# A change to a kernel

A Trainium2 kernel in raw Bass. Each change is traced through the code before it is run; then its result is given, and at the end why.

## The inputs

From the reference program:

~~~python
kernel_name = 'mk_flamingo_gated_d2_seqx_r8_036ee3'
~~~

The reference program's inputs, by name, type and shape:

~~~text
x: float32 [4, 512, 128]
ctx_1024: float32 [4, 154, 128]
itok_BxSx64_0_2047: int32 [4, 512, 64]
g_xattn: float32 [2]
g_ffn: float32 [2]
L0_xattn_W_q: float32 [128, 128]
L0_xattn_W_kv_down: float32 [128, 128]
L0_xattn_W_kv_up: float32 [256, 128]
L0_xattn_W_out: float32 [128, 128]
L0_ffn_ln_gamma: float32 [128]
L0_ffn_ln_beta: float32 [128]
L0_ffn_router_w: float32 [8, 128]
L0_ffn_gate_up_w: float32 [8, 768, 128]
L0_ffn_down_w: float32 [8, 128, 384]
L0_ffn_shared_gate_up_w: float32 [256, 128]
L0_ffn_shared_down_w: float32 [128, 128]
L1_xattn_Wqkv: float32 [384, 128]
L1_xattn_Wout: float32 [128, 128]
L1_xattn_b_out: float32 [128]
L1_xattn_Wgate: float32 [128, 128]
L1_xattn_b_gate: float32 [128]
L1_xattn_gamma: float32 [128]
L1_xattn_beta: float32 [128]
L1_ffn_gate_w: float32 [128, 8]
L1_ffn_gate_b: float32 [8]
L1_ffn_w1: float32 [8, 128, 512]
L1_ffn_b1: float32 [8, 512]
L1_ffn_w2: float32 [8, 512, 128]
L1_ffn_b2: float32 [8, 128]
~~~

## The kernel

This version passes the check below. Parts that the changes do not touch are left out, as marked.

~~~python
import concourse.bass as bass
from concourse import mybir
from contextlib import ExitStack
import numpy as np
fp32, bf16, fp16, i32 = mybir.dt.float32, mybir.dt.bfloat16, mybir.dt.float16, mybir.dt.int32
ALU = mybir.AluOpType
ACT = mybir.ActivationFunctionType
AX = mybir.AxisListType
P = 128
D = 128
B, LQ, NK = 4, 512, 154
T = B * LQ // P
TB = LQ // P
# ... lines 14 to 18 left out
E = 8
# ... lines 20 to 22 left out
T0 = (2 * T + E - 1 + 3) // 4 * 4
# ... lines 24 to 36 left out
WQ0, WDOWN, WUPK, WUPV, WOUT0, WQ1, WK1, WV1, WOUT1, WGATE, SG, SU, SD, SMALL, EXP0 = range(15)
B1C, G0C, BE0C, G1C, BE1C, RTC = 0, E * F1, E * F1 + 1, E * F1 + 2, E * F1 + 3, E * F1 + 4
B2C = RTC + E
NBLK = EXP0 + 9 * E
NWMISC = 24
class Ring:
    def __init__(self, slots, full, free):
        self.slots, self.full, self.free, self.made, self.used = slots, full, free, 0, 0
    def next_free(self, pe):
        n = len(self.slots)
        if self.made >= n:
            pe.wait_ge(self.free, self.made - n + 1)
        self.made += 1
        return self.slots[(self.made - 1) % n]
    def next_full(self, eng):
        self.used += 1
        eng.wait_ge(self.full, self.used)
        return self.slots[(self.used - 1) % len(self.slots)]
class Chain:
    def __init__(self, eng, step):
        self.eng, self.step, self.count, self.last = eng, step, {}, None
    def do(self, ins, sem=None):
        sem = self.step if sem is None else sem
        k = id(sem)
        self.count[k] = self.count.get(k, 0) + 1
        ins.then_inc(sem, 1)
        self.last = (sem, self.count[k])
    def own(self):
        self.eng.wait_ge(*self.last)
def build(nc, ins, out, stop=4):
    ctx = ExitStack()
    with ctx:
# ... lines 69 to 73 left out
        at = {}
        def sem(name):
            if name not in sems:
                sems[name] = ctx.enter_context(nc.semaphore("s_" + name))
            return sems[name]
        X = sb("X", [P, T, D])
        XN = sb("XN", [P, T, D])
        NT = sb("NT", [P, B, LQ])
        NWB = sb("NWB", [P, 27 * P])
# ... lines 83 to 86 left out
        OT = NWB[:, 2048:2560]
        ZG = NWB[:, 2560:3072]
        MX = NWB[:, 3072:3136].rearrange("p (t h) -> p t h", t=TB)
        LG = NWB[:, 3136:3264].rearrange("p (t e) -> p t e", t=T)
        YT = NWB[:, 0:E * CAP]
        WT = sb("WT", [P, NBLK, P])
        W1 = WT[:, EXP0:EXP0 + E * F1, :].rearrange("p (e k) n -> p e (k n)", e=E)
        W2 = WT[:, EXP0 + E * F1:EXP0 + 2 * E * F1, :].rearrange("p (e k) n -> p e k n", e=E)
        WR = WT[:, WDOWN:WDOWN + 2, :]
        QSB = sb("QSB", [P, 4096])
        QS = QSB[:, :].bitcast(bf16).rearrange("p (i j q) -> p i j q", i=2, j=H // 2)
        KS = sb("KS", [P, 2, H // 2, B * NP], bf16)
        V = sb("V", [P, 2, B, P])
        VR = sb("VR", [P, 2, B, 4 * HD])
        VS = sb("VS", [P, 5, 4, 64])
        LBB = sb("LBB", [P, 4096])
        LB = LBB[:, :].bitcast(fp16).rearrange("p (s q) -> p s q", s=4)
        BIAS = sb("BIAS", [P, 2, LQ])
        BG = sb("BG", [P, 10240])
        ONEH = BG[:, 0:4096].bitcast(bf16).rearrange("p (g b q) -> p g b q", b=NLO, q=GQ)
        CNT = BG[:, 4096:9216].bitcast(bf16).rearrange("p (g c) -> p g c", c=NHI * GQ)
        PM = BG[:, 0:8192].rearrange("p (h q) -> p h q", h=H)
        PR = BG[:, 8192:10240].rearrange("p (g q) -> p g q", g=4)
        HB = BG[:, 0:4096].rearrange("p (s q) -> p s q", s=8)
        RT = BG[:, 4096:4096 + 5 * T * E].rearrange("p (r t e) -> p r t e", r=5, t=T)
        EIF = BG[0:1, 4736:4736 + T0 * E].rearrange("p (i e) -> p i e", e=E)
# ... lines 113 to 119 stand in the diff
        IDX = NT[:, 0:2, :].rearrange("p b q -> p (b q)").bitcast(i32)
        IDW = NT[:, 2:4, :].rearrange("p b q -> p (b q)").bitcast(i32)
        CTX = QSB[:, 0:1024].rearrange("p (m b d) -> p m b d", m=2, b=B)
        CTN = QSB[:, 1024:2048].rearrange("p (m b d) -> p m b d", m=2, b=B)
        CXT = QSB[:, 2048:2048 + B * NP]
        CLT = QSB[:, 2048 + B * NP:2048 + 2 * B * NP]
        PRT = sb("PRT", [P, 3, B * NP], bf16)
        TF = sb("TF", [P, 2, B * NP])
        COS = sb("COS", [P, LQ])
        SIN = sb("SIN", [P, LQ])
        ID32 = sb("ID32", [P, P])
        ID16 = sb("ID16", [P, P], fp16)
        IDB = sb("IDB", [P, P], bf16)
        TRI = sb("TRI", [P, P], bf16)
        ONB = sb("ONB", [P, P], bf16)
        ONF = sb("ONF", [1, P])
        KEY = sb("KEY", [P, T, E])
        ROW = sb("ROW", [2, P])
        GBR = sb("GBR", [1, E])
        GW = sb("GW", [P, E])
        TG = sb("TG", [P, 4])
        ST = sb("ST", [P, 8, 6])
        MV = sb("MV", [P, 8, 2])
        RS = sb("RS", [P, 8])
        EPT = sb("EPT", [P, 8])
        NHF = sb("NHF", [P, 8])
        MS = sb("MS", [H, LQ], bf16)
        IX = sb("IX", [P, 2, T], i32)
# ... lines 148 to 154 left out
        R1 = sb("R1", [P, 4, T])
        MK = sb("MK", [P, T, E], bf16)
        WC = sb("WC", [P, 2, T])
        A = ctx.enter_context(nc.psum_tensor("A", [P, 4, 512], fp32))
        S = [pb(f"PS{i}") for i in range(2)]
        R = [pb(f"PR{i}") for i in range(2)]
        rS = Ring([s[:, :] for s in S], sem("S_full"), sem("S_free"))
        rR = Ring([r[:, :] for r in R], sem("R_full"), sem("R_free"))
# ... lines 163 to 204 left out
        def _(pe):
            mm, tr = nc.tensor.matmul, nc.tensor.transpose
            pe.wait_ge(sem("idb"), 16)
            pe.wait_ge(sem("digits"), 2)
            for i in range(2):
                z = rR.next_free(pe).bitcast(bf16)
# ... lines 211 to 213 left out
            def weights(groups, first):
                for g, (lo, hi) in enumerate(groups, first):
                    r = rR if g in DVE_W else rS
                    z = r.next_free(pe)
# ... lines 218 to 225 left out
            def transposed(src, nbanks=2):
                for i in range(2):
                    z = rR.next_free(pe)
# ... lines 229 to 234 left out
            def project(lhsT, src):
                for i in range(2):
                    z = rR.next_free(pe)
                    mm(z[:, 0:2 * NP], lhsT, src[:, 2 * NP * i:2 * NP * i + 2 * NP], start=True, stop=True).then_inc(rR.full, 1)
            def values(src, wv):
                z = rR.next_free(pe)
                for b in range(B):
                    last = mm(z[:, P * b:P * b + P], src[:, NP * b:NP * b + P], wv, start=True, stop=True)
                last.then_inc(rR.full, 1)
                z = rR.next_free(pe)
                for j in range(4):
                    for b in range(B):
                        last = mm(z[32 * j:32 * j + 32, P * b:P * b + P], src[:, NP * b + P:NP * b + NP], wv, start=True, stop=True)
# ... lines 248 to 252 left out
            project(WT[:, WDOWN, :], CXT)
            evacuated()
            project(WT[:, WUPK, :], CLT)
            values(CLT, WT[:, WUPV, :])
# ... lines 257 to 260 left out
            for i in range(2):
                for w in (WT[:, WK1, :], WR[:, 1, :]):
                    z = rR.next_free(pe)
                    mm(z[:, 0:2 * NP], w, CXT[:, 2 * NP * i:2 * NP * i + 2 * NP], start=True, stop=True).then_inc(rR.full, 1)
            values(CXT, WT[:, WV1, :])
# ... lines 266 to 270 left out
            for ch in range(1024 // NCH):
                pe.wait_ge(sem("onehot"), ch + 1)
                for i in range(2 * NCH // 64):
                    half, q = divmod(i, NCH // 64)
                    r = rR if i % 2 else rS
                    z = r.next_free(pe)
                    p0 = 64 * half
                    for g in range(16):
                        t0 = 64 * q + GQ * g
                        last = mm(z[:, 20 * g:20 * g + 20], ONEH[p0:p0 + 64, t0 // GQ, :, :].rearrange("p b q -> p (b q)"), ONEA[p0:p0 + 64, :, t0:t0 + GQ],
# ... lines 281 to 284 left out
            for b in range(B):
                z0 = rR.next_free(pe)
                for r in range(GQ):
                    sel = IDB[:, r:P:GQ]
                    for a in range(4):
                        last = mm(z0[32 * a:32 * a + 32, P * r:P * r + P], sel, CNT[:, P * b:P * b + P, GQ * a + r], start=True, stop=True)
                last.then_inc(rR.full, 1)
                z1 = rR.next_free(pe)
                for r in range(GQ):
                    sel = IDB[:, r:P:GQ]
                    for a in range(4):
                        last = mm(z1[32 * a:32 * a + 32, P * r:P * r + P], sel, CNT[:, P * b:P * b + P, GQ * 4 + r], start=True, stop=True)
                last.then_inc(rR.full, 1)
            xn = [0]
            def tokens_t(s, b):
                xn[0] += 1
                pe.wait_ge(sem("xn"), xn[0])
                z = rR.next_free(pe)
                for t in range(TB):
                    src = XM[:, t, :] if s == 2 else XN[:, TB * b + t, :]
                    last = tr(z[:, P * t:P * t + P], src, ID32[:, :])
                last.then_inc(rR.full, 1)
                evacuated()
            def q_proj(l, b):
                for w in ((WT[:, WQ0, :],) if l == 0 else (WT[:, WQ1, :], WR[:, 0, :])):
                    z = rR.next_free(pe)
                    mm(z, w, NT[:, b, :], start=True, stop=True).then_inc(rR.full, 1)
# ... lines 312 to 315 left out
            def nat(l, b, i):
# ... lines 317 to 319 left out
                z = rA.next_free(pe)
                qs, ks = QS[:, (l * B + b) % 2, :, P * t:P * t + P], KS[:, l, :, NP * b:NP * b + NK]
                for a in range(2):
                    zz = z[:, a, :].rearrange("p (h n) -> p h n", h=2)
                    if l == 0:
                        q0 = LQ * b + P * t
                        mm(zz[:, :, P:NK], LB[0:NR, 3, q0:q0 + P], twice(ID16[0:NR, 0:NK - P]), start=True, stop=False, skip_group_check=True)
                        mm(zz[:, :, 0:P], LB[:, 2, q0:q0 + P], twice(ID16[:, :]), start=False, stop=False, skip_group_check=True)
                    p0 = 64 * a
                    for h in range(2):
                        last = mm(zz[:, h, 0:NK], qs[p0:p0 + MROW, 2 * g + h, :], ks[p0:p0 + MROW, 2 * g + h, :],
                                  start=(l == 1 and h == 0), stop=(h == 1), skip_group_check=True)
                last.then_inc(rA.full, 1)
            def m_tr(l, b):
                pe.wait_ge(rA.free, rA.made)
                z = rR.next_free(pe)
# ... lines 336 to 339 left out
            def scores(l, b, g):
# ... lines 341 to 345 left out
                for j in range(4):
                    z = rS.next_free(pe)
                    pair = 4 * (g // 2) + j
                    mm(z, ks[:, pair, NP * b:NP * b + P], qs[:, pair, :], start=True, stop=True).then_inc(rS.full, 1)
                    at["exp", l, b, g, j] = rS.made
                z = rS.next_free(pe)
                for j in range(4):
                    pair = 4 * (g // 2) + j
                    last = mm(z[32 * j:32 * j + 32, :], ks[:, pair, NP * b + P:NP * b + NP], qs[:, pair, :], start=True, stop=True)
# ... lines 355 to 357 left out
            def weighted(l, b, g):
# ... lines 359 to 361 left out
                if g % 2 == 0:
                    zo[0] = rR.next_free(pe)
                z = zo[0][64 * (g % 2):64 * (g % 2) + 64, :]
                pe.wait_ge(sem("weighed"), 5 * (4 * i + g + 1))
                for j in range(4):
                    mm(z, VS[:, j, g, :], PM[:, 4 * g + j, :], start=(j == 0), stop=False)
                last = mm(z, VS[:, 4, g, :], PR[:, g, :], start=False, stop=True)
# ... lines 369 to 373 left out
            def divide_in():
                for half in range(2):
                    z = rR.next_free(pe)
                    for t in range(TB):
                        last = tr(z[:, P * t:P * t + P], SGM[:, half, P * t:P * t + P], ID32[:, :])
                    last.then_inc(rR.full, 1)
            def turn():
                evacuated()
                z = rR.next_free(pe)
                for t in range(TB):
                    last = tr(z[:, P * t:P * t + P], O[:, t, :], ID32[:, :])
                last.then_inc(rR.full, 1)
            def out_proj(l):
                evacuated()
                z = rR.next_free(pe)
                for t in range(TB):
                    last = mm(z[:, P * t:P * t + P], OT[:, P * t:P * t + P], WT[:, WOUT0 if l == 0 else WOUT1, :], start=True, stop=(l == 0))
                    if l:
                        last = mm(z[:, P * t:P * t + P], pick(0), ROW[:, :], start=False, stop=True)
                last.then_inc(rR.full, 1)
            def gate(b):
                z = rR.next_free(pe)
                for t in range(TB):
                    last = tr(z[:, P * t:P * t + P], AC[:, t, :], ID32[:, :])
                last.then_inc(rR.full, 1)
                evacuated()
                z = rR.next_free(pe)
                for t in range(TB):
                    mm(z[:, P * t:P * t + P], O[:, t, :], WT[:, WGATE, :], start=True, stop=False)
# ... lines 403 to 408 stand in the diff
                    pe.wait_ge(sem("lb"), 2 * B)
                    evacuated()
                    pe.wait_ge(sem("spread_k"), 16 * 2 * 3 * 2)
                    pe.wait_ge(sem("ones"), 3)
                for b in range(2):
                    tokens_t(2 * l, b)
                    q_proj(l, b)
                for i in range(16):
                    nat(l, 0, i)
                m_tr(l, 0)
                for b in range(B + 1):
                    for g in range(4):
                        if b < B:
                            scores(l, b, g)
                        if b + 1 < B:
                            for i in range(4 * g, 4 * g + 4):
                                nat(l, b + 1, i)
                        if g == 0 and b:
                            evacuated()
                            divide_in()
                        if g == 1 and b:
                            turn()
                            out_proj(l)
                        if b < B and g:
                            weighted(l, b, g - 1)
                        if g == 2:
                            if l and b:
                                evacuated()
                                gate(b - 1)
                            if b + 2 < B:
                                tokens_t(2 * l, b + 2)
                                q_proj(l, b + 2)
                    if b < B:
# ... lines 442 to 458 stand in the diff
                mk = MK[:, :, :]
                mm(z[:, 0:T * E], TRI[:, :], mk.rearrange("p t e -> p (t e)"), start=True, stop=False, skip_group_check=True)
                for t in range(T - 1):
                    n = T - 1 - t
                    last = mm(z[:, E * (t + 1):E * T].rearrange("p (t e) -> p t e", e=E), ONB[:, :], mk[:, t:t + 1, :].broadcast_to([P, n, E]),
                              start=False, stop=(l == 1 and t == T - 2), skip_group_check=True)
                if l == 0:
                    for t in range(T):
                        last = mm(z[:, E * T:E * T + E], ONB[:, :], mk[:, t, :], start=False, stop=(t == T - 1), skip_group_check=True)
                last.then_inc(rR.full, 1)
            def rows_t(k):
                z = rR.next_free(pe)
                for t in range(TB):
                    last = tr(z[:, P * t:P * t + P], RW[:, TB * k + t, :], ID32[:, :])
# ... lines 473 to 481 stand in the diff
                    if b < B:
                        z = rA.next_free(pe)
                        mm(z[:, 0, :], WT[:, SG, :], NT[:, b, :], start=True, stop=True)
                        mm(z[:, 1, :], WT[:, SU, :], NT[:, b, :], start=True, stop=True).then_inc(rA.full, 1)
                    if b:
                        pe.wait_ge(rA.free, base + b)
                        z = rR.next_free(pe)
                        for t in range(TB):
                            last = mm(z[:, P * t:P * t + P], HB[:, 4 + (b - 1) % 2, P * t:P * t + P], WT[:, SD, :], start=True, stop=True)
                        last.then_inc(rR.full, 1)
                pe.wait_ge(sem("experts"), 1)
                regs = [pe.alloc_register(f"expert{i}") for i in range(NREG)]
                blocks = {}
                base = rA.made
                pe.wait_ge(sem("rows_in0_0"), 16)
                rows_t(0)
                for i in range(T0 + 2):
                    if i < T0:
                        if i % NREG == 0:
                            pe.load(regs, EI[0:1, i:i + NREG])
                            for k in range(NREG):
                                blocks[i + k] = pe.snap(regs[k], min_val=EXP0, max_val=EXP0 + 9 * (E - 1))
                        pe.wait_ge(rR.free, at["rows_t", i // TB])
                        xt = XT[:, i // TB % 8, P * (i % TB):P * (i % TB) + P]
                        z = rA.next_free(pe)
                        for k in range(2):
                            w = WT[:, bass.ds(blocks[i] + F0 * k, F0), :].rearrange("p a n -> p (a n)")
                            last = mm(z[:, k, 0:FF0], xt, w, start=True, stop=True)
                        last.then_inc(rA.full, 1)
                        if i % TB == 1 and i // TB + 1 < T0 // TB:
                            if i < TB:
                                pe.wait_ge(sem("rows_in0_1"), 16)
                            rows_t(i // TB + 1)
                    if 1 <= i <= T0:
                        pe.wait_ge(rA.free, base + i)
                        z = rS.next_free(pe)
                        for k in range(F0):
                            last = tr(z[:, P * k:P * k + P], HB[:, (i - 1) % 2, P * k:P * k + P], ID32[:, :])
                        last.then_inc(rS.full, 1)
                        at["hidden_t", i - 1] = rS.made
                    if i >= 2:
                        pe.wait_ge(rS.free, at["hidden_t", i - 2])
                        z = rR.next_free(pe)
                        for k in range(F0):
                            w = WT[:, bass.ds(blocks[i - 2] + (2 * F0 + k), 1), :].rearrange("p a n -> p (a n)")
                            last = mm(z[:, 0:P], HB[:, 2 + i % 2, P * k:P * k + P], w, start=(k == 0), stop=(k == F0 - 1))
                        last.then_inc(rR.full, 1)
# ... lines 529 to 537 stand in the diff
                    pe.wait_ge(sem("rows_in1_%d" % k), 16)
                def down(e):
                    pe.wait_ge(rE.free, 2 * (e + 1))
                    pe.wait_ge(rO.free, 2 * (e + 1))
                    z = rR.next_free(pe)
                    for j in range(F1):
                        last = mm(z[:, 0:CAP], W2[:, e, j, :], HB[:, (e % 2) * 4 + j, 0:CAP], start=(j == 0), stop=(j == F1 - 1))
                    last.then_inc(rR.full, 1)
                    at["down1", e] = (rR.full, rR.made)
                def up(e, js):
                    for j in js:
                        r = rO if j % 2 else rE
                        z = r.next_free(pe)
                        mm(z[:, 0:CAP], W1[:, e, P * j:P * j + P], XTF[:, CAP * e:CAP * e + CAP], start=True, stop=True).then_inc(r.full, 1)
                XTF = XT.rearrange("p g q -> p (g q)")
                rows_t(0)
                for e in range(E + 2):
                    if e < E:
                        pe.wait_ge(rR.free, at["rows_t", xt_upto(e) - 1])
                        up(e, (0, 1))
                    if e + 1 < E:
                        for k in range(xt_upto(e), xt_upto(e + 1)):
                            rows_t(k)
                    if 1 <= e <= E:
                        down(e - 1)
                    if e < E:
                        up(e, (2, 3))
                    if e >= 2:
                        for k in range(yt_upto(e - 3), yt_upto(e - 2)):
                            pe.wait_ge(rR.free, at["down1", e - 2][1])
                            z = rR.next_free(pe)
# ... lines 569 to 576 left out
            attention(1)
# ... lines 578 to 581 left out
        def _(sp):
# ... lines 583 to 610 left out
            w(SMALL, ins["L1_ffn_b1"].rearrange("e (k p) -> (e k) p", p=P), E * F1, B1C)
            for c, n in ((G0C, "L0_ffn_ln_gamma"), (BE0C, "L0_ffn_ln_beta"), (G1C, "L1_xattn_gamma"), (BE1C, "L1_xattn_beta")):
                w(SMALL, ins[n].rearrange("(a n) -> a n", a=1), 1, c)
            w(SMALL, ins["L1_ffn_b2"], E, B2C)
            w(SMALL, ins["L0_ffn_router_w"], E, RTC)
# ... lines 616 to 629 left out
            sp.dma_start(GBR[:, :], ins["L1_ffn_gate_b"].rearrange("(a n) -> a n", a=1)).then_inc(sem("consts"), 16)
            sp.dma_start(GW[:, :], ins["L1_ffn_gate_w"]).then_inc(sem("consts"), 16)
# ... lines 632 to 668 left out
            def expert_rows(l, first):
                sp.wait_ge(sem("scattered"), 16 * 2 * T * (l + 1))
# ... lines 671 to 706 left out
        def _(pool):
# ... lines 708 to 710 left out
            c.do(pool.memset(NW[:, SMALL // 9, SMALL % 9, :], 0.0), sem("small_clear")); c.own()
# ... lines 712 to 715 left out
            c.do(pool.memset(ONF[:, :], 1.0), sem("ones")); c.own()
# ... lines 717 to 723 left out
                for g in range(4):
                    src = NW[:, blk // 9, blk % 9, :].rearrange("p (g j u d) -> p g u j d", g=2, j=4, u=2)[:, g // 2, g % 2]
                    dst = NW[:, 1, 5 + i, 32 * g:32 * g + 32].rearrange("p (j d) -> p j d", j=4)
                    c.do(nc.gpsimd.tensor_copy(dst, src), sem("wout"))
            def rstd(k, n):
                pool.wait_ge(sem("stats"), k)
                c.do(nc.gpsimd.tensor_tensor(RS[:, 0:n], MV[:, 0:n, 1], EPT[:, 0:n], ALU.add))
                c.own()
                c.do(nc.gpsimd.tensor_tensor(RS[:, 0:n], RS[:, 0:n], NHF[:, 0:n], ALU.pow), sem("rstd"))
            rstd(1, 8)
            n = 1
            def stationary(l, b):
                i = l * B + b
                if i:
                    pool.wait_ge(*at["weighted", i - 1])
                else:
                    pool.wait_ge(rR.free, at["values", 0])
                for j in range(4):
                    src = V[:, l, b, :].rearrange("p (g j u d) -> p j g u d", g=2, j=4, u=2)[:, j]
                    dst = VS[:, j, :, HD * j:HD * j + HD].rearrange("p (g u) d -> p g u d", u=2)
                    c.do(nc.gpsimd.tensor_copy(dst, src), sem("vs")); c.own()
                    rows = slice(32 * j, 32 * j + 32)
                    c.do(nc.gpsimd.tensor_copy(VS[rows, 4, :, HD * j:HD * j + HD],
                                               VR[rows, l, b, :].rearrange("p (g d) -> p g d", g=4)), sem("vs")); c.own()
            def rstds(k):
                nonlocal n
# ... lines 750 to 761 stand in the diff
                pool.wait_ge(sem("rows_known"), l + 1)
                pool.wait_ge(sem("cleared"), 16 * 3)
                for t in range(T):
                    for ch in range(2):
                        nc.gpsimd.indirect_dma_start(rows_in[l], bass.IndirectOffsetOnAxis(IX[:, ch, t:t + 1], 0), XN[:, t, :], None,
                                                     bounds_check=ROWS[l] - 1, oob_is_err=False).then_inc(sem("scattered"), 16)
                pool.wait_ge(sem("rows_out"), 16 * (T0 // TB + (T1 // TB if l else 0)))
                for t in range(T):
# ... lines 770 to 783 stand in the diff
            c = Chain(act, sem("act_step"))
            act.wait_ge(sem("consts"), 16 * 13)
            c.do(nc.scalar.activation(TG[:, :], TG[:, :], ACT.Tanh), sem("tanh"))
            for g, (lo, hi) in enumerate(GROUPS):
                if g not in DVE_W:
                    z = rS.next_full(act)
                    c.do(nc.scalar.activation(WT[:, lo:hi, :].rearrange("p k n -> p (k n)"), z[:, 0:(hi - lo) * P], ACT.Copy), rS.free)
            for i in range(16):
                z = rS.next_full(act)
                c.do(nc.scalar.activation(CNT[:, cnt_group(2 * i):cnt_group(2 * i) + 16, :].rearrange("p g c -> p (g c)"),
                                          z[:, 0:16 * NHI * GQ], ACT.Copy), rS.free)
            def exps(l, b, between=None):
                if l * B + b:
                    act.wait_ge(*at["weighted", l * B + b - 1])
                for g in range(4):
                    for j in range(5):
                        z = rS.next_full(act)
                        dst = PM[:, 4 * g + j, :] if j < 4 else PR[:, g, :]
                        c.do(nc.scalar.activation(dst, z, ACT.Exp), rS.free)
                    if g == 3 and between:
                        between()
            for b in range(B):
                exps(0, b)
            if stop <= 1:
                return
            act.wait_ge(sem("lg_ready"), 1)
            c.do(nc.scalar.activation(RT[:, 0], RT[:, 0], ACT.Exp), sem("lg_exp"))
# ... lines 811 to 838 left out
            for e in range(E):
                if e >= 2:
                    act.wait_ge(*at["down1", e - 2])
                for j in range(0, F1, 2):
                    z = rE.next_full(act)
                    c.do(nc.scalar.activation(HB[:, (e % 2) * 4 + j, 0:CAP], z[:, 0:CAP], ACT.Relu,
                                              bias=WT[:, SMALL, B1C + e * F1 + j:B1C + e * F1 + j + 1]), rE.free)
        @block.vector
        def _(dve):
# ... lines 848 to 868 left out
            for g, (lo_, hi_) in enumerate(GROUPS[:5]):
                if g in DVE_W:
                    z = rR.next_full(dve)
                    c.do(v.tensor_copy(WT[:, lo_:hi_, :].rearrange("p k n -> p (k n)"), z[:, 0:(hi_ - lo_) * P]), rR.free)
# ... lines 873 to 920 left out
            for i, blk in enumerate((WQ1, WK1)):
                s4 = WT[:, blk, :].rearrange("p (u e n) -> p u e n", u=2, e=2)
# ... lines 923 to 926 left out
            g1, b1 = WT[:, SMALL, G1C:G1C + 1], WT[:, SMALL, BE1C:BE1C + 1]
# ... lines 928 to 943 left out
            for g, (lo_, hi_) in enumerate(GROUPS):
                if g >= 5 and g in DVE_W:
                    z = rR.next_full(dve)
                    c.do(v.tensor_copy(WT[:, lo_:hi_, :].rearrange("p k n -> p (k n)"), z[:, 0:(hi_ - lo_) * P]), rR.free)
# ... lines 948 to 963 left out
            def norms(s, b):
                if s == 0:
                    dve.wait_ge(sem("x_in%d" % b), 16)
                t0 = TB * b
                twice = s in (1, 2)
                norm(lambda t: XN[:, t0 + t, :], lambda t: X[:, t0 + t, :], TB, None if twice else sem("xn"))
                if twice:
                    dst = (lambda t: XN[:, t0 + t, :]) if s == 1 else (lambda t: XM[:, t, :])
                    norm(dst, lambda t: XN[:, t0 + t, :], TB, sem("xn"))
            def tokens(s, b):
                g = {1: G0C, 2: G1C}.get(s)
                z = rR.next_full(dve)
                if g is None:
                    c.do(v.tensor_copy(NT[:, b, :], z), rR.free)
                else:
                    c.do(v.tensor_scalar(NT[:, b, :], z, WT[:, SMALL, g:g + 1], WT[:, SMALL, g + 1:g + 2], ALU.mult, ALU.add), rR.free)
# ... lines 980 to 1014 left out
                c.do(v.tensor_copy(SGM[:, half, :], z), rR.free)
            def divided():
                for half in range(2):
                    z = rR.next_full(dve)
                    sums = z.rearrange("p (n s j d) -> p n s j d", s=2, j=4, d=HD)[:, :, 1, :, 0]
                    c.do(v.reciprocal(RC[:, half, :, :], sums)); c.own()
                    vals = z.rearrange("p (t u s j d) -> p t u s j d", u=2, s=2, j=4, d=HD)
                    rc = RC[:, half, :, :].rearrange("p (t u) j -> p t u j", u=2)
                    for u in range(2):
                        g = 2 * half + u
                        r4 = rc[:, :, u, :].rearrange("p t (j a) -> p t j a", a=1).broadcast_to([P, TB, 4, HD])
                        c.do(v.tensor_tensor(O[:, :, 32 * g:32 * g + 32].rearrange("p t (j d) -> p t j d", j=4), vals[:, :, u, 0], r4, ALU.mult),
                             rR.free if u else None)
            def turned():
                z = rR.next_full(dve)
                c.do(v.tensor_copy(OT[:, :], z), rR.free)
            def residual(b, z, free, g, last):
                xs = X[:, TB * b:TB * b + TB, :].rearrange("p t d -> p (t d)")
                out_sem = sem("x_out") if last and free is None else free
                c.do(v.scalar_tensor_tensor(xs, z, TG[:, g:g + 1], xs, ALU.mult, ALU.add), out_sem); c.own()
                if last and free is not None:
                    c.do(v.tensor_copy(RS[:, 0:1], RS[:, 0:1]), sem("x_out")); c.own()
            dve.wait_ge(sem("tanh"), 1)
            def attention(l):
                last = stop == 2 * l + 1
                for b in range(2):
# ... lines 1041 to 1046 stand in the diff
                def projected(b):
                    z = rR.next_full(dve)
                    if l == 0:
                        residual(b, z, rR.free, 0, last)
                    else:
                        c.do(v.tensor_copy(AC[:, :, :].rearrange("p t d -> p (t d)"), z), rR.free)
                def gate_in(b):
                    z = rR.next_full(dve)
                    c.do(v.tensor_copy(O[:, :, :].rearrange("p t d -> p (t d)"), z), rR.free)
                    z = rR.next_full(dve)
                    c.do(v.tensor_copy(ZG[:, :], z), rR.free)
                def gated(b):
                    a = AC[:, :, :].rearrange("p t d -> p (t d)")
                    rs = XN[:, TB * b:TB * b + TB, :].rearrange("p t d -> p (t d)")
                    c.do(v.tensor_tensor(a, a, rs, ALU.subtract))
                    dve.wait_ge(sem("gate_tanh"), b + 1)
                    c.do(v.tensor_scalar(ZG[:, :], ZG[:, :], 0.5, 0.5, ALU.mult, ALU.add)); c.own()
                    c.do(v.tensor_tensor(a, a, ZG[:, :], ALU.mult)); c.own()
                    c.do(v.tensor_tensor(a, a, rs, ALU.add)); c.own()
                    residual(b, a, None, 1, last)
                for b in range(B + 1):
                    for g in range(4):
                        if b + 1 < B:
                            for i in range(4 * g, 4 * g + 4):
                                max_unit(i)
                        if b < B:
                            weigh(l, b, g)
                        if g == 0 and b:
                            divided()
                        if g == 1 and b:
                            turned()
                            projected(b - 1)
                        if g == 1 and b + 2 < B:
                            norms(2 * l, b + 2)
                        if g == 2:
                            if b < B:
                                raw(0)
                            if l and b:
                                gate_in(b - 1)
                            if b + 2 < B:
                                tokens(2 * l, b + 2)
# ... lines 1088 to 1097 stand in the diff
                return
            def bc(ap):
                return ap.rearrange("p (t a) -> p t a", a=1).broadcast_to([P, T, E])
            def op(out_, a, b, f, done=None):
                c.do(v.tensor_tensor(out_, a, b, f), done); c.own()
            def one(out_, a, s1, s2, f1, f2=None):
                c.do(v.tensor_scalar(out_, a, s1, s2, f1, f2) if f2 is not None else v.tensor_scalar(out_, a, s1, None, f1)); c.own()
            def red(out_, a, f):
                c.do(v.tensor_reduce(out_, a, AX.X, f)); c.own()
            def top(p, onehot, best, tmp):
                red(best, p, ALU.max)
                op(tmp, p, bc(best), ALU.is_equal)
                op(tmp, tmp, KEY[:, :, :], ALU.mult)
                red(R1[:, 3, :], tmp, ALU.max)
                op(onehot, tmp, bc(R1[:, 3, :]), ALU.is_equal)
            def routing(l):
                p, o1, o2, tmp = RT[:, 0], RT[:, 1], RT[:, 2], RT[:, 3]
                red(R1[:, 0, :], LG[:, :, :], ALU.max)
                op(p, LG[:, :, :], bc(R1[:, 0, :]), ALU.subtract, sem("lg_ready"))
                dve.wait_ge(sem("lg_exp"), 2 * l + 1)
                red(R1[:, 0, :], p, ALU.add)
                c.do(v.reciprocal(R1[:, 0, :], R1[:, 0, :])); c.own()
                op(p, p, bc(R1[:, 0, :]), ALU.mult)
                top(p, o1, R1[:, 1, :], tmp)
                one(tmp, o1, -2.0, None, ALU.mult)
                op(RT[:, 4], p, tmp, ALU.add)
# ... lines 1124 to 1139 left out
                rank = z[:, 0:T * E].rearrange("p (t e) -> p t e", e=E)
                if l == 0:
                    one(NI[:, :], z[:, T * E:T * E + E], float(P - 1), None, ALU.add)
                    one(NI[:, :], NI[:, :], 7, None, ALU.arith_shift_right)
                    one(CS[:, 2, 4:], NI[:, :], 0.0, None, ALU.add)
                    op(CS[:, 0, 4:], CS[:, 2, 4:], CS[:, 2, 3:3 + E], ALU.add)
                    op(CS[:, 1, 4:], CS[:, 0, 4:], CS[:, 0, 2:2 + E], ALU.add)
                    op(CS[:, 0, 4:], CS[:, 1, 4:], CS[:, 1, 0:E], ALU.add)
                    op(EIF, IOT[:, :].rearrange("p (i a) -> p i a", a=1).broadcast_to([1, T0, E]), CS[0:1, 0:1, 4:].broadcast_to([1, T0, E]), ALU.is_ge)
                    red(EIS, EIF, ALU.add)
                    one(EIS, EIS, float(E - 1), 9.0, ALU.min, ALU.mult)
                    c.do(v.tensor_scalar(EI[:, :], EIS, float(EXP0), None, ALU.add), sem("experts"))
                    op(CS[:, 2, 4:], CS[:, 0, 4:], CS[:, 2, 4:], ALU.subtract)
                    one(CS[:, 2, 4:], CS[:, 2, 4:], float(P), -1.0, ALU.mult, ALU.add)
                    c.do(v.tensor_tensor(tmp, rank, CS[:, 2:3, 4:].broadcast_to([P, T, E]), ALU.add), rR.free); c.own()
                else:
                    one(RT[:, 4], rank, CAP + 0.5, float(2 * E * CAP), ALU.is_ge, ALU.mult)
                    one(tmp, KEY[:, :, :], float(-CAP), float(CAP * E - 1), ALU.mult, ALU.add)
                    op(tmp, tmp, RT[:, 4], ALU.add)
                    c.do(v.tensor_tensor(tmp, tmp, rank, ALU.add), rR.free); c.own()
                for ch, o in enumerate((o1, o2)):
                    op(RT[:, 4], o, tmp, ALU.mult)
                    red(R1[:, 3, :], RT[:, 4], ALU.add)
                    c.do(v.tensor_scalar(IX[:, ch, :], R1[:, 3, :], float(ROWS[l]), None, ALU.min), sem("rows_known") if ch else None); c.own()
            def came_back(l, b):
                dve.wait_ge(sem("back%d" % b), 16 * 2 * TB * (l + 1))
                for ch in range(2):
                    for t in range(TB * b, TB * b + TB):
                        done = sem("x_out") if ch and t == TB * b + TB - 1 and stop == 2 * l + 2 else None
# ... lines 1169 to 1186 stand in the diff
                slot = (rA.used - 1) % 2
                dve.wait_ge(sem("silu"), k + 1)
                c.do(v.tensor_tensor(dst, SGM[:, k % 2, 0:w], A[:, 2 * slot + 1, 0:w], ALU.mult), rA.free)
            def rows_t(k, l):
                z = rR.next_full(dve)
                if l == 0:
                    c.do(v.tensor_scalar(XT[:, k % 8, :], z, WT[:, SMALL, G0C:G0C + 1], WT[:, SMALL, BE0C:BE0C + 1], ALU.mult, ALU.add), rR.free)
                else:
                    c.do(v.tensor_copy(XT[:, k, :], z), rR.free)
            def experts0():
                for b in range(B + 1):
                    if b < B:
                        hidden(b, HB[:, 4 + b % 2, :], LQ)
                    if b:
                        residual(b - 1, rR.next_full(dve), rR.free, 2, False)
                rows_t(0, 0)
                for i in range(T0 + 2):
                    if i < T0:
                        if i % TB == 1 and i // TB + 1 < T0 // TB:
                            rows_t(i // TB + 1, 0)
                        if i >= 2:
                            dve.wait_ge(rS.full, at["hidden_t", i - 2])
                        hidden(B + i, HB[:, i % 2, 0:FF0], FF0)
                    if i >= 2:
                        z = rR.next_full(dve)
                        c.do(v.tensor_copy(RW[:, i - 2, :], z[:, 0:P]), rR.free)
            def experts1():
                rows_t(0, 1)
                for e in range(E + 2):
                    for js in ((1,), (3,)):
                        if e < E:
                            for j in js:
                                z = rO.next_full(dve)
                                bb = WT[:, SMALL, B1C + e * F1 + j:B1C + e * F1 + j + 1]
                                c.do(v.tensor_scalar(HB[:, (e % 2) * 4 + j, 0:CAP], z[:, 0:CAP], bb, 0.0, ALU.add, ALU.max), rO.free)
                        if js == (1,):
# ... lines 1223 to 1225 left out
                            if 1 <= e <= E:
                                z = rR.next_full(dve)
                                c.do(v.tensor_scalar(YT[:, CAP * (e - 1):CAP * e], z[:, 0:CAP], WT[:, SMALL, B2C + e - 1:B2C + e], None, ALU.add), rR.free)
# ... lines 1229 to 1235 left out
            attention(1)
# ... lines 1237 to 1240 left out
def _constants():
# ... lines 1242 to 1247 left out
    cos = np.cos(ang.astype(np.float64)).astype(f).T[rows]
    sin = np.sin(ang.astype(np.float64)).astype(f).T[rows]
# ... lines 1250 to 1253 left out
        at = (np.arange(n) + 0.5) * (P / n) - 0.5
        w = np.maximum(0.0, 1.0 - np.abs(at[:, None] - np.arange(P)[None, :]))
        return w / w.sum(1, keepdims=True)
    bias = (resize(LQ) @ small @ resize(NK).T).T
    full = np.zeros((NP, LQ))
    full[:NK] = np.exp(bias)
    full = full.astype(f)
    return {
# ... lines 1262 to 1265 left out
        "c_key": np.broadcast_to(np.arange(E, 0, -1, dtype=f), (P, T, E)).copy(),
# ... lines 1267 to 1284 left out
~~~

## The check

Each version is built for the chip and then run in the instruction-level simulator with its race detector on. The run must end, and the outputs must be finite and agree with the reference within bounds. A version can fail by a data race, a semaphore race, a deadlock, NaN or inf, wrong values, a read of memory that it has not written, or a refusal by the build. The simulator fills memory that was never written with NaN and refuses most reads of bytes that still belong to an earlier tile.

## Change 1, to the kernel above

~~~diff
--- before.py
+++ after.py
@@ -113,7 +113,7 @@
         EIS = BG[0:1, 4736 + T0 * E:4736 + T0 * E + T0]
         RW = BG[:, 5120:10240].rearrange("p (t d) -> p t d", t=T0)
         XT = LBB[:, :].rearrange("p (g q) -> p g q", q=LQ)
-        GA = QSB[:, :].rearrange("p (c t d) -> p c t d", c=2, t=T)
+        GA = BG[:, 0:4096].rearrange("p (c t d) -> p c t d", c=2, t=T)
         ONEA = LBB[:, 0:640].bitcast(bf16).rearrange("p (a q) -> p a q", a=NHI)
         DIG = LBB[:, 1024:2048].bitcast(bf16).rearrange("p (i q) -> p i q", i=2)
         DIGT = LBB[:, 2048:3072].bitcast(bf16).rearrange("p (i q) -> p i q", i=2)
@@ -403,6 +403,14 @@
                     last = mm(z[:, P * t:P * t + P], pick(1), ROW[:, :], start=False, stop=True)
                 last.then_inc(rR.full, 1)
                 at["gate", b] = rR.made
+            def router(l, b):
+                z = rR.next_free(pe)
+                for t in range(TB):
+                    w = WT[:, SMALL, RTC:RTC + E] if l == 0 else GW[:, :]
+                    last = mm(z[:, E * t:E * t + E], NT[:, b, P * t:P * t + P], w, start=True, stop=(l == 0))
+                    if l:
+                        last = mm(z[:, E * t:E * t + E], ONF[:, :], GBR[:, :], start=False, stop=True)
+                last.then_inc(rR.full, 1)
             def attention(l):
                 if l == 0:
                     pe.wait_ge(sem("consts"), 16 * 13)
@@ -442,17 +450,12 @@
                         weighted(l, b, 3)
                     if b + 1 < B:
                         m_tr(l, b + 1)
+                    if b and stop > 2 * l + 1:
+                        tokens_t(2 * l + 1, b - 1)
+                        router(l, b - 1)
             attention(0)
             if stop <= 1:
                 return
-            def router(l, b):
-                z = rR.next_free(pe)
-                for t in range(TB):
-                    w = WT[:, SMALL, RTC:RTC + E] if l == 0 else GW[:, :]
-                    last = mm(z[:, E * t:E * t + E], NT[:, b, P * t:P * t + P], w, start=True, stop=(l == 0))
-                    if l:
-                        last = mm(z[:, E * t:E * t + E], ONF[:, :], GBR[:, :], start=False, stop=True)
-                last.then_inc(rR.full, 1)
             def ranks(l):
                 pe.wait_ge(sem("mask"), l + 1)
                 z = rR.next_free(pe)
@@ -473,9 +476,6 @@
                 last.then_inc(rR.full, 1)
                 at["rows_t", k] = rR.made
             def ffn0():
-                for b in range(B):
-                    tokens_t(1, b)
-                    router(0, b)
                 ranks(0)
                 base = rA.made
                 for b in range(B + 1):
@@ -529,9 +529,6 @@
                         at["down0", i - 2] = rR.made
                 at["ffn0", 0] = (rR.full, rR.made)
             def ffn1():
-                for b in range(B):
-                    tokens_t(3, b)
-                    router(1, b)
                 ranks(1)
                 pe.wait_ge(sem("w12"), 16 * 2 * E)
                 for k in range(2):
@@ -750,12 +747,15 @@
                 for _ in range(k):
                     n += 1
                     rstd(n, TB)
-            def attention(l, k):
+            def attention(l):
+                k, k_next = (1, 2) if l == 0 else (2, 1)
                 rstds(2 * k)
                 stationary(l, 0)
-                for b in range(B):
+                for b in range(B + 1):
                     if b + 2 < B:
                         rstds(k)
+                    if b and stop > 2 * l + 1:
+                        rstds(k_next)
                     if b + 1 < B:
                         stationary(l, b + 1)
             def travel(l):
@@ -770,14 +770,12 @@
                     for ch in range(2):
                         nc.gpsimd.indirect_dma_start(GA[:, ch, t, :], None, rows_out[l], bass.IndirectOffsetOnAxis(IX[:, ch, t:t + 1], 0)
                                                      ).then_inc(sem("back%d" % (t // TB)), 16)
-            attention(0, 1)
+            attention(0)
             if stop > 1:
-                rstds(2 * B)
                 travel(0)
             if stop > 2:
-                attention(1, 2)
+                attention(1)
             if stop > 3:
-                rstds(B)
                 travel(1)
         @block.scalar
         def _(act):
@@ -1041,6 +1039,9 @@
                     norms(2 * l, b)
                     tokens(2 * l, b)
                     q_parts(l, b)
+                for b in range(2, B):
+                    if l:
+                        came_back(0, b)
                 for i in range(16):
                     max_unit(i)
                 m_rows(l, 0)
@@ -1088,10 +1089,16 @@
                                 q_parts(l, b + 2)
                         if g == 3 and l and b:
                             gated(b - 1)
+                        if g == 3 and b and not last:
+                            norms(2 * l + 1, b - 1)
                     if b < B:
                         raw(1)
                     if b + 1 < B:
                         m_rows(l, b + 1)
+                    if b and not last:
+                        tokens(2 * l + 1, b - 1)
+                        z = rR.next_full(dve)
+                        c.do(v.tensor_copy(LG[:, TB * (b - 1):TB * b, :].rearrange("p t e -> p (t e)"), z[:, 0:TB * E]), rR.free)
                 c.own()
             attention(0)
             if stop <= 1:
@@ -1169,18 +1176,12 @@
                         c.do(v.scalar_tensor_tensor(X[:, t, :], GA[:, ch, t, :], WC[:, ch, t:t + 1], X[:, t, :], ALU.mult, ALU.add), done)
                     c.own()
             def ffn(l):
-                for b in range(B):
-                    norms(2 * l + 1, b)
-                    tokens(2 * l + 1, b)
-                    z = rR.next_full(dve)
-                    c.do(v.tensor_copy(LG[:, TB * b:TB * b + TB, :].rearrange("p t e -> p (t e)"), z[:, 0:TB * E]), rR.free)
-                c.own()
                 routing(l)
                 if l == 0:
                     experts0()
                 else:
                     experts1()
-                for b in range(B):
+                for b in range(B if l or stop == 2 else 2):
                     came_back(l, b)
             def hidden(k, dst, w):
                 rA.next_full(dve)
~~~

### Trace

1. The diff in order.
- GA moves from QSB to BG[:, 0:4096].
- PE: `router` moves ahead of `attention`. At the end of each trip with b ≥ 1, `tokens_t(2*l+1, b-1)` and `router(l, b-1)` are issued (ring rR, NT, sem xn).
- PE: the same loops leave `ffn0` and `ffn1`.
- Pool: attention runs B+1 trips with `rstds(k_next)`. The bulk `rstds(2*B)` and `rstds(B)` go.
- DVE: `came_back(0, 2..3)` moves into attention(1). `norms(2*l+1, b-1)` comes at g == 3, and `tokens` plus the LG copy come at the trip end. The `ffn` loop goes, and its `came_back` covers b = 0, 1 for l = 0.

2. GA size. 2·T·D = 2·16·128 = 4096 words, so GA ends exactly where RT begins (4096). EIF (4736) and RW (5120) lie above. HB and half of PM share 0:4096.

3. Does the gather overwrite live HB? Pool issues it after `pool.wait_ge(sem("rows_out"), 16 * (T0 // TB + ...))`, so every row tile has left for DRAM. Each layer-0 RW tile is copied from the rR result of a down matmul, which has already read HB[:, 2 + i % 2]. The transposes of HB[:, 0..1] precede those matmuls, and the shared-expert reads of HB[:, 4..5] come earlier still in PE order. In layer 1 the outgoing rows derive from YT, whose copies follow the down matmuls over all HB slots. The full count closes both cases.

4. Can ACT write PM in layer 1 while `came_back(0, 2)` or `came_back(0, 3)` still reads GA? `exps(1,0)` itself waits only on weighted 3 of layer 0, which was met long ago. Its real gate is `rS.next_full`, which needs `scores(1,0,0)`. On PE, sixteen `nat(1,0,i)` and then `m_tr(1,0)` come first, and `m_tr` has `pe.wait_ge(rA.free, rA.made)`. Those frees come from DVE `max_unit(i)`, which stand after the two `came_back` calls. `came_back` ends each ch loop with `c.own()`, so its reads are complete before any `max_unit` is issued. The chain GA read → rA.free → scores → rS.full → PM write holds for b = 2 and 3. For b = 0, 1 the reads are earlier still.

5. Do `norms`, `tokens` and `q_parts(1, 0..1)` disturb the gathers still in flight? They write XM, XN and NT, and what q_parts makes ends in QS. QS is in QSB, which GA has now left. XM and any q_parts temporaries are also used at g = 1, 2 of trips in which PM and PR are live, so they cannot sensibly lie in BG. The XM definition is left out. XN is the scatter source. `came_back(0,0)` has already waited back0, whose gathers follow rows_out, and expert rows wait for all 16·2·T scatters, so the overwrite is ordered. X of tiles b = 2, 3 is first normed in attention(1) at g = 1 of trips b = 0 and b = 1, after `came_back(0,2..3)`.

6. Do rR productions and consumptions still pair? Trip b = 1 on PE: divide_in (2), turn, out_proj, weighted pair 0, gate (2, layer 1 only), tokens_t(b+2), q_proj, weighted pair 1, m_tr(2), then tokens_t(2l+1, 0), router. DVE takes divided (2), turned, projected, raw(0), gate_in (2), tokens, q_parts, raw(1), m_rows(2), tokens(2l+1, 0), LG copy. The orders agree. In trip b = 0 neither side adds anything. In trip 4 there is no weighted, raw, m_tr or m_rows, and both sides end with the new pair for b = 3. No accumulation in `zo` is open at the new point, because `weighted(l,b,3)` precedes it.

7. Do the xn counts match? Per trip DVE issues norms(2l, b+2) at g = 1, then norms(2l+1, b-1) at g = 3. PE calls tokens_t(2l, b+2) at g = 2 and the other at trip end. Trip 1 gives order 3, then 0', and trips 2, 3 and 4 give only primes. The order and the total of 8 per layer are the same on both.

8. Pool statistics. Layer 0: plain norms need one rstd, norms(1, ·) need two. k, k_next = 1, 2. Layer 1: 2, 1. Start: `rstds(2*k)` for b = 0, 1. Trip 1: rstds(k) for b = 3, rstds(k_next) for 0', then `stationary(l, 2)`. DVE requests them in that order. Trip 4 asks only k_next.

9. Does Pool's earlier blocking make a cycle? In trip 1 Pool waits for statistics that DVE makes at g = 3. DVE must first pass weigh(1, 0..3) and raw(0) of trip 1, needing scores, exps and weighted(1, 0..1). Those need stationary(1), already issued in Pool's trip 0. stationary(2) is needed only from trip 2. `gated` waits gate_tanh, which ACT makes from gate_in at g = 2, and which does not depend on the new norm. PE blocked at the new tokens_t has already issued everything that DVE needs up to there: scores, nat for b+1, weighted 3 and m_tr. No cycle appears. Trip 4 is similar, with no stationary.

10. Data the new norms touch. Layer 0: X of b-1 receives `residual` in projected at g = 1 with `c.own()`, so norms(1, b-1) at g = 3 reads the final value. XN of b-1 was transposed by PE before DVE's tokens(0, b-1). Layer 1: `rs` in `gated` is XN of b-1, and gated stands before the new norms and ends in an owned residual. NT[:, b-1] was last read by q_proj(l, b-1), earlier in PE order than the transpose that DVE's tokens waits for. `tokens_t` ends in `evacuated()`, so router reads the new NT. The body of `norm` is left out, and a scratch in SGM would now meet raw(0)'s live half. The printed tiles ST, MV and RS suggest none.

11. Router inputs. For layer 0, WT SMALL was evacuated before the attention work, and dozens of ring turns of rR and rS have passed by trip 1. GW and GBR come under `pe.wait_ge(sem("consts"), 16 * 13)`, and ONF under `ones` ≥ 3.

12. LG occupies NWB 3136:3264, beside OT, ZG and MX (ends 3136). YT covers NWB from 0 but is written only in experts1, after routing(1) has read LG. The attention ends with `c.own()`, whose last entry is the final LG copy on rR.free, so `routing` reads a finished LG. RT writes begin at 4096 inside PM, after raw(1) of b = 3 has seen the weighted matmuls complete.

13. Later reuse. routing(1) rewrites IX and WC only after `came_back(0,3)`, which waited for all gathers of its group; groups 0 to 2 were waited for earlier. For l = 1 `came_back` covers all B, and for l = 0 it covers 2 + 2, so each group is added exactly once.

14. Weighing. No fault was found in ring order, counts or aliasing. The riskiest new access is the read of GA in BG beside layer 1's PM writes, closed by `pe.wait_ge(rA.free, rA.made)` in `m_tr`. What remains is in unprinted lines (norm, XM, q_parts). The forecast is a pass.

Verdict before the run: it passes the check (chance of passing: 86 in 100).

### Result

The version failed with a data race.

~~~text
RaceCondition: Serialization hazard (Pool instruction with Q7 core 2 reading SBUF partitions 32-47 then Pool instruction with Q7 core 0 reading SBUF partitions 32-47): the earlier instruction completes at semaphore $163 >= 128 and engine Pool has only waited for $163 >= 0 when the current instruction issues; two Q7 cores both reading, or both writing, the same 16 SBUF partitions at the same time can corrupt data and hang the Pool engine (seen on trn2 hardware). Make the Pool engine wait for the earlier instruction's completion before it issues the current one.
Earlier instruction:
I-6103 :  PL DMACopy out=[dt.float32@BG_set+3456:[[10240, 128], [1, 128]]] in=[dt.float32@rows_out0_set:[[128, 5120], [1, 128]], dt.int32@IX_set+27:[[32, 128], [1, 1]], R[Pool_last_index_6101]] queue=qPoolDynamic mode=Copy oob_is_err=True cce_op=AluOpType.bypass single_packet=False ant_dge_precooked=False  update:S[s_back2]+=16
Current instruction:
I-6151 :  PL TensorCopy wait:S[s_vs]>=35 out=[dt.float32@VS_set+41992:[[1280, 32], [64, 4], [1, 8]]] in=[dt.float32@VR_set+8320:[[256, 32], [1, 32]]]  update:S[s_vs]++1
~~~

## Trying a fix

The message pairs an earlier Pool gather with a later Pool copy. IX_set+27 and BG_set+3456 give ch = 1, t = 11, so the gather counts on back2, full at 16 * 2 * TB = 128. VR_set+8320 is 32 * 256 + 128: `stationary(1, 0)`, j = 1. That copy starts at partition 32, so core 0 reads partitions that core 2 serves for the gather. Formerly all four `came_back(0, b)` preceded DVE's `norms(2, 0)`, and Pool's `rstds` inherited their waits through stats. The change moved b = 2, 3 behind `norms(2, 0)` and `norms(2, 1)`, so those statistics no longer cover back2 or back3. Pool must wait for both full counts before `stationary(1, 0)`. Placing the waits after `rstds(2 * k)` keeps DVE's moved order and lets the first norms proceed.

~~~diff
--- before.py
+++ after.py
@@ -751,4 +751,7 @@
                 k, k_next = (1, 2) if l == 0 else (2, 1)
                 rstds(2 * k)
+                if l:
+                    for b in range(2, B):
+                        pool.wait_ge(sem("back%d" % b), 16 * 2 * TB)
                 stationary(l, 0)
                 for b in range(B + 1):
~~~

Both gather groups are issued by `travel(0)` before these waits and depend on nothing later on Pool, so no cycle arises. Groups 0 and 1 remain covered through DVE and stats. The statistics instructions ahead of the waits start at partition 0 and match the gathers' core mapping. Layer 1's increments on back2 and back3 follow the waits in Pool order. The remaining risk is a second fault in left-out code, such as the scratch of `norm` or the placement of XM. Chance of passing: 85 in 100.

The patched version passed the check.

The pass shows that the two waits together remove the reported hazard; the patched version was not run on a chip. The patch cures the fault and keeps DVE's moved order. It gives up the overlap of the later gathers with all of `stationary(1, 0)`, though both copies at j = 0 and the first at j = 1 start at partition 0 and could precede the waits. So the try's statement that Pool must wait before `stationary(1, 0)` was stricter than needed: the waits are due before the second copy at j = 1. The back3 wait was not tested alone.

## Why change 1 failed

The deciding rule comes from the check's message: two Q7 cores must not both read, or both write, the same 16 partitions at once, so Pool must wait for the earlier instruction's completion. Before the change, DVE's four `came_back` waits all stood ahead of the statistics that `rstds` waits for, so Pool learned of every gather at second hand. The hazard is real on trn2, so a chip can be harmed (not run).

The trace in hindsight. Step 8 listed Pool's `rstds` and `stationary` and compared them only with DVE's statistics order. Step 9 asked only about a cycle. Neither placed those copies beside the gathers issued just before them on the same queue. Step 4 set the GA reads of `came_back` only against PM writes by ACT, which step 14 kept as the riskiest access, and step 5 set the gathers in flight only against the DVE work.

It was assumed that moving `came_back(0, 2..3)` mattered only for the order of accesses to shared data and for cycles. The removed order also protected Pool from itself. The printed code showed it: no printed Pool wait on `back%d`, statistics of b = 0, 1 made before the moved `came_back`, and `rows = slice(32 * j, 32 * j + 32)`, which starts the VR operands at partition 32 for j = 1. The Trainium skill's page "GPSIMD Engine Reference" also warns that consecutive Pool instructions are no barrier between cores. The GA size and the ring and xn counts recheck as right; the pass forecast in step 14 did not hold, and neither did its statement that what remained lay in unprinted lines.

To carry over. When a change delays another engine's wait for Pool-issued DMAs, check whether Pool itself still learns of their completion before a Pool compute instruction that puts another core on the same 16 partitions, both reading or both writing. An operand that starts at a nonzero partition can do this, since its cores are counted from that start.
